# A change to a kernel

A Trainium2 kernel in Tile for eight cores. Each change is traced through the code before it is run; then its result is given, and at the end why.

## The inputs

From the reference program:

~~~python
kernel_name = 'mk_vit_tower_d1_tok_img1024_r4_0c5a11'
~~~

The reference program's inputs, by name, type and shape, before any split over the cores:

~~~text
x: bfloat16 [16, 3, 96, 96]
L0_tok_weight: bfloat16 [256, 768]
L0_tok_class_token: bfloat16 [1, 1, 256]
L0_tok_pos_embedding: bfloat16 [1, 1, 256]
L0_attn_Wqkv: bfloat16 [256, 768]
L0_attn_Wout: bfloat16 [256, 256]
L0_attn_bout: bfloat16 [256]
L0_ffn_w_q: bfloat16 [256, 512]
L0_ffn_w_k: bfloat16 [256, 512]
L0_ffn_w_gate: bfloat16 [256, 64]
L0_ffn_value_experts: bfloat16 [8, 8, 256, 64]
L0_ffn_output_experts: bfloat16 [8, 8, 64, 256]
~~~

## The kernel

This version passes the check below. Parts that the changes do not touch are left out, as marked.

~~~python
import numpy as np
import ml_dtypes
from concourse import bass, mybir
BF = mybir.dt.bfloat16
F32 = mybir.dt.float32
ALU = mybir.AluOpType
ACT = mybir.ActivationFunctionType
AX = mybir.AxisListType
NEG = -1.0e30
MAGIC = 12582912.0
P = 37
T = 74
def input_shard_spec():
    return {"x": (("core_a", "core_b", "hbm"), None, None, None)}
def _consts():
# ... lines 16 to 20 left out
            full[: a.shape[0]] = a
            cols[name] = (off, a.shape[0], a.shape[1])
            off += a.shape[1]
            parts.append(full)
        return np.concatenate(parts, 1).astype(bf), cols
    perm = np.zeros((72, 72))
    for b in range(2):
        for c in range(3):
            for h in range(6):
                for s in range(2):
                    perm[b * 36 + c * 12 + h * 2 + s, (c * 2 + s) * 12 + b * 6 + h] = 1
    a_items = [("perm", perm), ("eye6", np.eye(6)), ("ident", np.eye(128))]
    i2 = np.zeros((P, 128))
    i2[:, :P] = np.eye(P)
    i2[:, 64 : 64 + P] = np.eye(P)
    k = np.arange(P)
    onesb = np.zeros((128, 128))
    onesb[:P, :P] = 1
    onesb[64 : 64 + P, 64 : 64 + P] = 1
    i2x = np.zeros((128, P))
    i2x[:P] = np.eye(P)
    i2x[64 : 64 + P] = np.eye(P)
    swp = np.zeros((128, 128))
    for r in range(128):
        swp[r ^ 1, r] = 1
    sel = np.zeros((2, 128, 128))
    for u in range(2):
        for q in range(128):
            sel[u, 2 * (q % 64) + u, q] = 1
    l2 = np.zeros((2, T))
    l2[0] = 1
    l2[1, 0] = 1
    l2[1, P] = 1
    b_items = [
        ("i2", i2),
        ("mkq", np.where(k[:, None] > k[None, :], NEG, 0.0)),
        ("mqk", np.where(k[None, :] > k[:, None], NEG, 0.0)),
        ("onesb", onesb),
        ("i2x", i2x),
        ("swp", swp),
        ("sel0", sel[0]),
        ("sel1", sel[1]),
        ("l2", l2),
        ("rev", np.tile(8.0 - np.arange(8), (128, 1))),
    ]
    ca, acols = pack(a_items)
    i = np.arange(8, dtype=np.float32)
    theta = np.power(np.float32(10000.0), np.float32(-2.0) * (i - np.float32(1.0)) / np.float32(16)).astype(np.float32)
    ang = np.arange(P, dtype=np.float32)[:, None] * theta[None, :]
    cos, sin = np.cos(ang), np.sin(ang)
    r = np.arange(128)
    pair = (r % 16) // 2
    sgn = np.where(r % 2 == 0, -1.0, 1.0)
    ct = np.tile(cos[:, pair].T, (1, 2))
    st = np.tile((sin[:, pair] * sgn[None, :]).T, (1, 2))
    cs = np.where((r % 32 < 16)[:, None], ct, st)
    cb, bcols = pack(b_items + [("ct", ct), ("st", st), ("cs", cs)])
    return ca, acols, cb, bcols
def kernel(tc, ins, outs):
    nc = tc.nc
    ca_np, acols, cb_np, bcols = _consts()
    ca_d = nc.inline_tensor(ca_np, name="ca_const")
    cb_d = nc.inline_tensor(cb_np, name="cb_const")
    x = ins["x"]
    with (
        tc.sbuf_pool(name="sb", bufs=1) as sb,
        tc.psum_pool(name="ps", bufs=1) as pp,
    ):
      with tc.manual_schedule():
        def ps(name, shape, bank, dt=F32):
            return pp.tile(shape, dt, name=name, offset=bank * 2048)
        def st(name, shape, dt=BF):
            return sb.tile(shape, dt, name=name)
        mm = nc.tensor.matmul
        V_ = nc.vector
        S_ = nc.scalar
        G_ = nc.gpsimd
        X = st("X", [72, 768])
        CA = st("CA", list(ca_np.shape))
        W = st("W", [128, 2, 768])
# ... lines 101 to 108 stand in the diff
        V = st("V", [128, 4, 8, 4, 64])
        V2 = st("V2", [128, 4, 4, 4, 128])
        O = st("O", [128, 32, 256])
        S_.preload_act_table_set("natural_log_exp_and_others")
        dma = nc.sync.dma_start
        tw = ins["L0_tok_weight"].rearrange("(c p) n -> p c n", c=2)
        wor = ins["L0_attn_Wout"].rearrange("(c j r) n -> j r c n", j=4, r=16)
        vr = ins["L0_ffn_value_experts"].rearrange("e h (p c) k -> e p h (c k)", c=4)
        orr = ins["L0_ffn_output_experts"].rearrange("e (g h) k d -> g (h k) e d", h=2)
        Ov = O[:].rearrange("p (g e) d -> p g e d", g=4)
        pc = lambda n: ins[n].rearrange("(p c) n -> p c n", c=2)
# ... lines 120 to 126 stand in the diff
        S_.dma_start(out=W[:, 1], in_=tw[:, 1])
        wz = st("wz", [128, 512])
        V_.memset(wz[:, 0:256].bitcast(F32), 0.0)
        V_.memset(wz[:, 256:512].bitcast(F32), 0.0)
        onef = st("onef", [128, 128], F32)
        G_.memset(onef[:], 1.0)
        ones = st("ones", [128, 128])
# ... lines 134 to 139 stand in the diff
        xTs, sqs = [], []
        for i in range(2):
            xT = st(f"xT{i}", [128, 2, 2, 64])
            G_.memset(xT[:, :, :, 36:64].bitcast(F32), 0.0)
            xTs.append(xT)
            sqs.append(st(f"sq{i}", [128, 2, 2, 64]))
        v1 = st("v1", [128, 272])
        G_.memset(v1[:, 256:272], 0.0)
        G_.memset(Wo[:].bitcast(F32), 0.0)
        dma(out=Wqkv[:], in_=pc("L0_attn_Wqkv"))
        dma(out=CB[:], in_=cb_d[:, :])
        dma(out=R2[0:1, :], in_=ins["L0_tok_pos_embedding"][0])
        dma(out=R2[1:2, :], in_=ins["L0_tok_class_token"][0])
        dma(out=Wq[:], in_=pc("L0_ffn_w_q"))
        load_wo(0)
        load_wo(1)
# ... lines 156 to 163 stand in the diff
        for g in range(4):
            dma(out=Ov[:, g], in_=orr[g])
        def ca(name, rows=None, hi=None):
            o, r, n = acols[name]
            return CA[0 : (rows or r), o : o + (hi or n)]
        def cb(name, rows=None):
            o, r, n = bcols[name]
            return CB[0 : (rows or r), o : o + n]
        ident = ca("ident")
        warm = ps("warm", [128, 512], 5)
        def fill(n, cols=512):
            for _ in range(n):
                mm(warm[:, 0:cols], lhsT=wz[:, 0:128], rhs=wz[:, 0:cols], start=True, stop=True)
        A = st("A", [72, 6])
        X2 = st("X2", [72, 6, 128])
        Xw = X[:].rearrange("r (p w q) -> r w p q", p=8, w=6)
        X2w = X2[:].rearrange("r w (p q) -> r w p q", p=8)
        V_.tensor_reduce(out=A[:], in_=Xw, axis=AX.XY, op=ALU.max, apply_absolute_value=True)
        S_.copy(out=X2w[:, 0:4], in_=Xw[:, 0:4])
        G_.tensor_copy(out=X2w[:, 4:6], in_=Xw[:, 4:6])
        idp = st("idp", [128, 64, 2])
        o = acols["ident"][0]
        for u in range(2):
            r = slice(64 * u, 64 * u + 64)
            G_.tensor_copy(out=idp[r], in_=CA[r, o + 64 * u : o + 64 * u + 64].unsqueeze(2).broadcast_to([64, 64, 2]))
        psA = ps("psA", [6, 72], 3, BF)
        psX = ps("psX", [128, 6, 72], 2, BF)
        psU = ps("psU", [128, 1], 6)
        psW = [ps("psW0", [128, 3, 256], 0, BF), ps("psW1", [128, 3, 256], 1, BF)]
        psB = ps("psB", [128, 2, 6, 12], 4)
        WA = st("WA", [128, 2, 768])
        U16 = mybir.dt.uint16
        def wabs(c):
            V_.tensor_scalar(out=WA[:, c].bitcast(U16), in0=W[:, c].bitcast(U16), scalar1=0x7FFF, scalar2=None, op0=ALU.bitwise_and)
        def wsum(c):
            for g in range(6):
                mm(psU[:], lhsT=WA[:, c, g * 128 : g * 128 + 128], rhs=ones[:, 0:1], start=(c == 0 and g == 0), stop=(c == 1 and g == 5))
        def wtrans(c, gs):
            for g in gs:
                ch, s = g // 2, g % 2
                src = W[:, c, s * 384 : (s + 1) * 384].rearrange("o (n t) -> o t n", t=3)[:, ch]
                nc.tensor.transpose(out=psW[g // 3][:, g % 3, c * 128 : (c + 1) * 128], in_=src, identity=ident)
        fill(6)
        fill(1, 128)
        nc.tensor.transpose(out=psA[:], in_=A[:], identity=ca("perm"))
        for w in range(6):
            nc.tensor.transpose(out=psX[:, w], in_=X2[:, w], identity=ca("perm"))
        wabs(0)
        wtrans(0, range(6))
        M = st("M", [6, 12])
        V_.tensor_reduce(out=M[:], in_=psA[:].rearrange("w (g n) -> w n g", g=6), axis=AX.X, op=ALU.max)
        XS = st("XS", [128, 6, 72])
        S_.copy(out=XS[:], in_=psX[:])
        XTs = st("XTs", [128, 6, 72])
        Ms = st("Ms", [6, 2, 12], F32)
        V_.tensor_scalar(out=Ms[:, 1], in0=M[:], scalar1=1e-8, scalar2=1.0 / 127.0, op0=ALU.max, op1=ALU.mult)
        wabs(1)
        V_.reciprocal(out=Ms[:, 0], in_=Ms[:, 1])
        D = st("D", [6, 2, 6, 12], F32)
        def dexp(u, eng):
            eng.tensor_tensor(
                out=D[:, u], in0=Ms[:, u].unsqueeze(1).broadcast_to([6, 6, 12]),
                in1=ca("eye6").unsqueeze(2).broadcast_to([6, 6, 12]), op=ALU.mult,
            )
        def bcast(u):
            mm(psB[:, u].rearrange("p w n -> p (w n)"), lhsT=onef[0:6, :], rhs=D[:, u].rearrange("r w n -> r (w n)"), start=True, stop=True)
        dexp(0, V_)
        dexp(1, G_)
        V_.tensor_tensor(out=XTs[:], in0=XS[:], in1=XS[:], op=ALU.mult)
        wsum(0)
        wsum(1)
        bcast(0)
        asum = st("asum", [128, 1], F32)
        V_.tensor_copy(out=asum[:], in_=psU[:])
        MS = ps("MS", [128, 512], 2)
        psM2 = MS[:, 0:72]
        psS = ps("psS", [128, 1], 3)[:]
        wtrans(1, range(3))
        mm(psS, lhsT=onef[:], rhs=asum[:], start=True, stop=True)
        wtrans(1, range(3, 6))
        for g in range(6):
            mm(psM2.rearrange("p (w n) -> p w n", w=6), lhsT=ones[:], rhs=XTs[:].rearrange("p w (g n) -> p g w n", g=6)[:, g], start=(g == 0), stop=(g == 5))
        r0 = st("r0", [128, 72], F32)
        th = st("th", [128, 3], F32)
        nw = 1.0 / (256 * 768)
        U32 = mybir.dt.uint32
        Y = st("Y", [128, 6, 72], F32)
        V_.tensor_tensor(
            out=Y[:].rearrange("p g (n w) -> p w g n", w=6),
            in0=XS[:].rearrange("p w (g n) -> p w g n", g=6),
            in1=psB[:, 0].unsqueeze(2).broadcast_to([128, 6, 6, 12]),
            op=ALU.mult,
        )
        V_.tensor_scalar(out=th[:, 0:1], in0=psS, scalar1=0.5 * nw, scalar2=0.5e-5, op0=ALU.mult, op1=ALU.max)
        V_.tensor_scalar(out=th[:, 1:2], in0=psS, scalar1=-0.5 * nw, scalar2=-0.5e-5, op0=ALU.mult, op1=ALU.min)
        V_.tensor_scalar(out=th[:, 2:3], in0=psS, scalar1=0.5 * nw, scalar2=0.5e-5, op0=ALU.mult, op1=ALU.max)
        V_.tensor_scalar(out=th[:, 0:2].bitcast(U32), in0=th[:, 0:2].bitcast(U32), scalar1=1, scalar2=None, op0=ALU.bitwise_or)
        V_.tensor_scalar(out=Y[:], in0=Y[:], scalar1=MAGIC, scalar2=MAGIC - 128.0, op0=ALU.add, op1=ALU.max)
        XTq = st("XTq", [128, 6, 72])
        V_.tensor_scalar(out=XTq[:], in0=Y[:], scalar1=MAGIC + 127.0, scalar2=MAGIC, op0=ALU.min, op1=ALU.subtract)
        WT = st("WT", [128, 3, 256])
        G1 = st("G1", [128, 6, 256])
        G2 = st("G2", [128, 6, 256])
        S_.copy(out=WT[:], in_=psW[0][:])
        S_.activation(out=G1[:, 3:5], in_=psW[1][:, 0:2], func=ACT.Sign, bias=th[:, 1:2])
        S_.activation(out=r0[:], in_=psM2, func=ACT.Ln, scale=1.0 / 768.0, bias=eps6[:, 0:1])
        S_.activation(out=G2[:, 3:5], in_=psW[1][:, 0:2], func=ACT.Sign, bias=th[:, 0:1])
        S_.activation(out=r0[:], in_=r0[:], func=ACT.Exp, scale=-0.5)
        fill(4)
        bcast(1)
        psC = ps("psC", [128, 2, T], 3)
        for c in range(2):
            mm(psC[:, c], lhsT=R2[:].rearrange("r (o c) -> r c o", c=2)[:, c], rhs=cb("l2"), start=True, stop=True)
        hb = st("hb", [128, 2, T])
        h1 = st("h1", [128, 2, T], F32)
        psP = ps("psP", [128, 2, 512], 6)
        def tproj(G, gs, first=False, last=False):
            for g in gs:
                for c in range(2):
                    mm(psP[:, c, 0:72], lhsT=G[:, g].rearrange("p (o c) -> p c o", c=2)[:, c], rhs=XTq[:, g],
                       start=(first and g == gs[0]), stop=(last and g == gs[-1]))
        fill(2)
        V_.tensor_scalar(out=G1[:, 0:3], in0=WT[:], scalar1=th[:, 0:1], scalar2=2.0, op0=ALU.is_gt, op1=ALU.mult)
        V_.tensor_scalar(out=G2[:, 0:3], in0=WT[:], scalar1=th[:, 1:2], scalar2=-2.0, op0=ALU.is_lt, op1=ALU.mult)
        V_.tensor_scalar(out=G1[:, 5], in0=psW[1][:, 2], scalar1=th[:, 0:1], scalar2=2.0, op0=ALU.is_gt, op1=ALU.mult)
        V_.tensor_scalar(out=G2[:, 5], in0=psW[1][:, 2], scalar1=th[:, 1:2], scalar2=-2.0, op0=ALU.is_lt, op1=ALU.mult)
        tproj(G1, (0, 1, 2), first=True)
        tproj(G1, (3, 4))
        tproj(G2, (0, 1, 2))
# ... lines 293 to 311 stand in the diff
            w = Wqkv[:, :, src_off : src_off + 256].rearrange("p c (h r) -> p c h r", h=16)
            if not swap:
                G_.tensor_copy(out=d, in_=w)
            else:
                d = d.rearrange("p c h (i t) -> p c t h i", t=2)
                w = w.rearrange("p c h (i t) -> p c t h i", t=2)
                for c in range(2):
                    for t in range(2):
                        G_.tensor_copy(out=d[:, c, t], in_=w[:, c, 1 - t])
        pad(WX[1], 0, 256, False)
        pad(WX[1], 1, 256, False)
        pad(WX[0], 0, 0, False)
# ... lines 324 to 346 stand in the diff
            psv = ps(f"psvr{i}", [128, T + 1], bank)
            for c in range(2):
                mm(psv[:, 0:T].rearrange("p (b t) -> p b t", b=2), lhsT=oneb[:], rhs=sq[:, c, :, 0:P], start=(c == 0), stop=(c == 1))
            for c in range(2):
                mm(psv[:, T : T + 1], lhsT=sq[:, c].rearrange("p b t -> p (b t)"), rhs=oneb[:, 0:1], start=(c == 0), stop=(c == 1))
            return psv
        def ln_rstd(psv, i):
            rs = st(f"rs{i}", [128, T + 1], F32)
# ... lines 355 to 363 stand in the diff
        fl = lambda t: t[:].rearrange("p m b t -> p m (b t)")
        psK = ps("psK", [128, 4, T], 2)
        psQ = ps("psQ", [128, 4, T], 3)
        psKs = ps("psKs", [128, 4, T], 4)
        def proj(dst, lhs, rhs):
            for m in range(4):
# ... lines 370 to 378 stand in the diff
        qr = st("qr", [128, 4, 2, P])
        kr = st("kr", [128, 4, 2, P])
        m1 = st("m1", [128, 4, 2, P])
# ... lines 382 to 388 stand in the diff
        V_.tensor_tensor(out=fl(qu), in0=psQ[:], in1=rs[:, 0:T].unsqueeze(1).broadcast_to([128, 4, T]), op=ALU.mult)
        V_.tensor_scalar(out=r25[:], in0=rs[:, T : T + 1], scalar1=0.25, scalar2=None, op0=ALU.mult)
# ... lines 391 to 401 stand in the diff
            t = ps(name, [128, 2, 512], bank)
            return t, [t[:, i, 0:148].rearrange("p (m n) -> p m n", m=4) for i in range(2)]
        def init(tv, rhs):
            for v in tv:
                mm(v, lhsT=cb("i2", rows=128), rhs=rhs, start=True, stop=False, skip_group_check=True)
        def scores(tvs, q, k, K, js):
            for c in range(4):
                for j, tv in zip(js, tvs):
                    for b in range(2):
                        mm(tv[b * 64 : b * 64 + P, c], lhsT=k[32 * j : 32 * j + K, c, b], rhs=q[32 * j : 32 * j + K, c, b],
                           start=False, stop=(c == 3 and b == 1), skip_group_check=True)
        def expo(e, i, t):
# ... lines 414 to 419 stand in the diff
        init(suBv, zer)
# ... lines 421 to 443 stand in the diff
            for c in range(4):
                for j in (2 * j2, 2 * j2 + 1):
                    for b in range(2):
                        r = slice(b * 64, b * 64 + P)
                        hd = 4 * c + j
                        mm(psY[32 * j : 32 * j + 32, b, c * P : c * P + P], lhsT=v1[r, 16 * hd : 16 * hd + 32], rhs=er[r, j, c], start=True, stop=True, skip_group_check=True)
        yT = st("yT", [128, 4, 2, P])
        V_.tensor_tensor(
            out=yT[:].rearrange("p c b t -> p b c t"), in0=psY[:, :, 0:148].rearrange("p b (c t) -> p b c t", c=4),
# ... lines 453 to 488 stand in the diff
        key = st("key", [128, 8, 8], F32)
        m8 = st("m8", [128, 8], F32)
        ge = st("ge", [128, 8], F32)
        gm = st("gm", [128, 4, 8, 2])
        q2 = st("q2", [128, 4, 2, P])
        k2 = st("k2", [128, 4, 2, P])
        rb = rs2[:, 0:T].unsqueeze(1).broadcast_to([128, 4, T])
        V_.tensor_reduce(out=ml[:], in_=psG[:], axis=AX.X, op=ALU.max, negate=True)
        V_.tensor_tensor(out=eq[:], in0=psG[:], in1=ml[:].unsqueeze(2).broadcast_to([128, 8, 8]), op=ALU.add)
        V_.scalar_tensor_tensor(out=key[:], in0=eq[:], scalar=0.0, in1=cb("rev").unsqueeze(1).broadcast_to([128, 8, 8]), op0=ALU.is_ge, op1=ALU.mult)
# ... lines 499 to 512 stand in the diff
        GO = st("GO", [128, 32, T])
        ea = st("ea", [128, 2, 4, P])
        rd2 = st("rd2", [128, 2, 148], F32)
        gT = st("gT", [128, T])
        nm = st("nm", [128, 2, 4])
        DD = st("DD", [128, 2, 4, P])
        bt = lambda ap: ap.rearrange("p i (b t) -> p i b t", b=2)
        def values(c, t, aa):
            for a in aa:
                for f in range(4):
# ... lines 523 to 530 stand in the diff
                for rho in range(2):
                    e = exp_of(c * 8 + rho * 4 + i)
                    r = slice(64 * rho, 64 * rho + 64)
                    mm(t[rho][:, i, 0:T], lhsT=Z[r, 2 * e : 2 * e + 2].rearrange("r a k -> r (a k)"), rhs=gT[r], start=True, stop=True, skip_group_check=True)
# ... lines 535 to 614 stand in the diff
                r = slice(b * 64, b * 64 + P)
# ... lines 616 to 644 stand in the diff
        res = st("res", [T, 256])
        S_.copy(out=res[:].rearrange("t (d c) -> t c d", c=2), in_=psR[:])
      every = st("every", [T, 8, 256])
      with tc.collective(replica_groups=[list(range(8))], shared_outs=[every[:]], sems=1) as cc:
          (recv,) = cc.sems
          inc = cc.remote_dma_broadcast_einops(every[:], res[:], remote_sem=recv, repeat="R p f -> S p R f")
          cc.wait_inc(recv, inc, acquire=[every[:]])
      ov = outs[0].rearrange("(r b) t d -> (b t) r d", b=2)
      nc.sync.dma_start(out=ov[:, 0:4], in_=every[:, 0:4])
      S_.dma_start(out=ov[:, 4:8], in_=every[:, 4:8])
~~~

## The check

Each version is built for the chip and then run in the instruction-level simulator with its race detector on. The run must end, and the outputs must be finite and agree with the reference within bounds. A version can fail by a data race, a semaphore race, a deadlock, NaN or inf, wrong values, a read of memory that it has not written, or a refusal by the build. The simulator fills memory that was never written with NaN and refuses most reads of bytes that still belong to an earlier tile. Tile gives a tile its slot at its first write; tiles of one tag take their slots in the order in which the code first writes them, while other ready work may be reordered; a deadlock over slots is found when the kernel is built.

## Change 1, to the kernel above

~~~diff
--- before.py
+++ after.py
@@ -101,8 +101,8 @@
         Wqkv = st("Wqkv", [128, 2, 768])
         R2 = st("R2", [2, 256])
         CB = st("CB", list(cb_np.shape))
-        Wo = st("Wo", [128, 4, 256])
-        Bo = st("Bo", [1, 256])
+        Wo = st("Wo", [128, 5, 256])
+        WoC = st("WoC", [128, 5, 256])
         Wg = st("Wg", [128, 2, 64])
         Wq = st("Wq", [128, 2, 512])
         Wk = st("Wk", [128, 2, 512])
@@ -120,7 +120,7 @@
         def load_v(e):
             dma(out=V[64 * (e % 2) : 64 * (e % 2) + 64, e // 2].rearrange("p h c k -> p h (c k)"), in_=vr[e])
         def load_wo(j):
-            dma(out=Wo[32 * j : 32 * j + 16], in_=wor[j])
+            dma(out=Wo[32 * j : 32 * j + 16, 0:4], in_=wor[j])
         dma(out=X[:], in_=x.rearrange("b c (h s p) w -> (b c h s) (p w)", s=2, p=8))
         S_.dma_start(out=CA[:], in_=ca_d[:, :])
         dma(out=W[:, 0], in_=tw[:, 0])
@@ -134,6 +134,10 @@
         G_.memset(ones[:], 1.0)
         oneb = st("oneb", [128, 128])
         G_.memset(oneb[:], 1.0 / 256)
+        noneb = st("noneb", [128, 128])
+        G_.memset(noneb[:], -1.0 / 256)
+        tpb = st("tpb", [128, 2, T])
+        G_.memset(tpb[:].rearrange("p c (b t) -> p c b t", b=2)[:, :, :, 0:1], 0.0)
         eps6 = st("eps6", [128, 2], F32)
         G_.memset(eps6[:, 0:1], 1e-6)
         G_.memset(eps6[:, 1:2], 1e-5)
@@ -156,8 +160,8 @@
         dma(out=Wk[:], in_=pc("L0_ffn_w_k"))
         load_wo(2)
         load_wo(3)
+        dma(out=Wo[0:1, 4], in_=ins["L0_attn_bout"].rearrange("(o n) -> o n", o=1))
         load_v(0)
-        dma(out=Bo[:], in_=ins["L0_attn_bout"].rearrange("(o n) -> o n", o=1))
         dma(out=Wg[:], in_=pc("L0_ffn_w_gate"))
         for e in range(1, 8):
             load_v(e)
@@ -293,19 +297,26 @@
         tproj(G1, (5,))
         tproj(G2, (3, 4))
         tproj(G2, (5,), last=True)
-        S_.copy(out=h1[:], in_=psC[:])
         S_.copy(out=hb[:], in_=psC[:])
         dq = st("dq", [128, 72], F32)
         V_.scalar_tensor_tensor(
-            out=dq[:].rearrange("p (n w) -> p w n", w=6), in0=psB[:, 1], scalar=th[:, 2:3],
-            in1=r0[:].rearrange("p (w n) -> p w n", w=6), op0=ALU.mult, op1=ALU.mult,
+            out=dq[:].rearrange("p (n w) -> p n w", w=6), in0=psB[:, 1], scalar=th[:, 2:3],
+            in1=r0[:].rearrange("p (w n) -> p n w", w=6), op0=ALU.mult, op1=ALU.mult,
         )
+        psm0 = ps("psm0", [128, 2, 512], 0)
+        for c in range(2):
+            mm(psm0[:, c, 0:T], lhsT=R2[:].rearrange("r (o c) -> r c o", c=2)[:, c], rhs=cb("l2"), start=True, stop=False)
+            for c2 in range(2):
+                mm(psm0[:, c, 0:T], lhsT=noneb[:], rhs=hb[:, c2], start=False, stop=False)
         fill(2)
-        tp = st("tp", [128, 2, 72], F32)
-        V_.tensor_tensor(out=tp[:], in0=psP[:, :, 0:72], in1=dq[:].unsqueeze(1).broadcast_to([128, 2, 72]), op=ALU.mult)
         pv = lambda t: t[:].rearrange("p c (b t) -> p c b t", b=2)[:, :, :, 1:P]
-        tpv = tp[:].rearrange("p c (b t) -> p c b t", b=2)
-        V_.tensor_tensor(out=pv(hb), in0=tpv, in1=pv(h1), op=ALU.add)
+        dqv = dq[:].rearrange("p (b t) -> p b t", b=2).unsqueeze(1).broadcast_to([128, 2, 2, 36])
+        pPv = psP[:, :, 0:72].rearrange("p c (b t) -> p c b t", b=2)
+        for c in range(2):
+            V_.tensor_tensor(out=pv(tpb)[:, c], in0=pPv[:, c], in1=dqv[:, c], op=ALU.mult)
+        for c2 in range(2):
+            for c in range(2):
+                mm(psm0[:, c, 0:T], lhsT=noneb[:], rhs=tpb[:, c2], start=False, stop=(c2 == 1))
         WX = [st(f"WX{i}", [128, 2, 4, 4, 32]) for i in range(2)]
         def pad(dst, half, src_off, swap):
             d = dst[:].rearrange("p c m j (f r) -> p c f (m j) r", f=2)[:, :, half]
@@ -324,23 +335,23 @@
         pad(WX[0], 1, 0, True)
         Z = st("Z", [128, 64, 64])
         G_.tensor_copy(out=Z[:].bitcast(F32), in_=idp[:].bitcast(F32).broadcast_to([128, 64, 32]))
-        gv = st("gv", [128, 32, T])
-        gs = st("gs", [128, 16, 2, 64])
-        G_.memset(gs[:].rearrange("p i b t -> p (i b) t")[:, :, 36:64].bitcast(F32), 0.0)
+        gv = st("gv", [128, 32, 2, 64])
+        G_.memset(gv[:].rearrange("p i b t -> p (i b) t")[:, :, 36:64].bitcast(F32), 0.0)
         for a in range(4):
             for u in range(2):
                 G_.tensor_copy(
                     out=V2[:, a].bitcast(F32).rearrange("p c f (u k) -> p c f u k", u=2)[:, :, :, u],
                     in_=V[:, a].bitcast(F32).rearrange("p (c u) f k -> p c u f k", u=2)[:, :, u],
                 )
-        def ln_center(h, i, bank):
-            psm = ps(f"psm{i}", [128, T], bank)
-            for c in range(2):
-                mm(psm[:], lhsT=oneb[:], rhs=h[:, c], start=(c == 0), stop=(c == 1))
-            V_.tensor_tensor(
-                out=xTs[i][:, :, :, 0:P], in0=h[:].rearrange("p c (b t) -> p c b t", b=2),
-                in1=psm[:].rearrange("p (b t) -> p b t", b=2).unsqueeze(1).broadcast_to([128, 2, 2, P]), op=ALU.subtract,
-            )
+        wom = st("wom", [128, 5], F32)
+        junk = st("junk", [128, 256])
+        for m in range(5):
+            S_.activation(out=junk[:], in_=Wo[:, m], func=ACT.Copy, scale=1.0 / 256, accum_out=wom[:, m : m + 1])
+        def center_wo(ms):
+            for m in ms:
+                V_.tensor_scalar(out=WoC[:, m], in0=Wo[:, m], scalar1=wom[:, m : m + 1], scalar2=None, op0=ALU.subtract)
+        def ln_center(a, b, i):
+            V_.tensor_tensor(out=xTs[i][:, :, :, 0:P], in0=a, in1=b, op=ALU.add)
             V_.tensor_tensor(out=sqs[i][:], in0=xTs[i][:], in1=xTs[i][:], op=ALU.mult)
         def ln_var(i, bank):
             sq = sqs[i]
@@ -355,9 +366,9 @@
             S_.activation(out=rs[:], in_=psv[:], func=ACT.Ln, bias=eps6[:, 1:2])
             S_.activation(out=rs[:], in_=rs[:], func=ACT.Exp, scale=-0.5)
             return rs
+        bt4 = lambda ap: ap.rearrange("p c (b t) -> p c b t", b=2)
         fill(2)
-        ln_center(hb, 0, 0)
-        V_.tensor_tensor(out=pv(h1), in0=tpv, in1=pv(h1), op=ALU.add)
+        ln_center(bt4(psm0[:, :, 0:T]), bt4(tpb[:]), 0)
         xT = xTs[0]
         xTf = [xT[:, c].rearrange("p b t -> p (b t)") for c in range(2)]
         xTt = [xT[:, c, :, 0:P] for c in range(2)]
@@ -370,9 +381,9 @@
                 for c in range(2):
                     mm(dst[:, m].rearrange("p (b t) -> p b t", b=2), lhsT=lhs(m, c), rhs=rhs[c], start=(c == 0), stop=(c == 1))
         wx = lambda W_: (lambda m, c: W_[:, c, m].rearrange("p j r -> p (j r)"))
-        fill(2)
+        fill(1)
         proj(psK, wx(WX[1]), xTt)
-        psvr0 = ln_var(0, 1)
+        psvr0 = ln_var(0, 0)
         proj(psQ, wx(WX[0]), xTt)
         qu = st("qu", [128, 4, 2, P])
         ku = st("ku", [128, 4, 2, P])
@@ -382,7 +393,7 @@
         m2 = st("m2", [128, 4, 2, P])
         r25 = st("r25", [128, 1], F32)
         tab = lambda n: cb(n).unsqueeze(1).broadcast_to([128, 4, T])
-        S_.copy(out=fl(ku), in_=psK[:])
+        V_.tensor_copy(out=fl(ku), in_=psK[:])
         rs = ln_rstd(psvr0, 0)
         mm(psKs[:], lhsT=cb("swp"), rhs=fl(ku), start=True, stop=True)
         V_.tensor_tensor(out=fl(m1), in0=fl(ku), in1=tab("ct"), op=ALU.mult)
@@ -391,11 +402,6 @@
         V_.tensor_tensor(out=fl(m2), in0=psKs[:], in1=tab("st"), op=ALU.mult)
         V_.tensor_tensor(out=kr[:], in0=m1[:], in1=m2[:], op=ALU.add)
         V_.tensor_tensor(out=fl(qr), in0=fl(qu), in1=tab("cs"), op=ALU.mult)
-        fill(2)
-        psV = ps("psV", [128, 256], 2)
-        for c in range(2):
-            mm(psV[:], lhsT=xTf[c], rhs=Wqkv[:, c, 512:768], start=(c == 0), stop=(c == 1))
-        S_.activation(out=v1[:, 0:256], in_=psV[:], func=ACT.Copy, scale=rs[:, T : T + 1])
         zer = wz[:, 0:148].rearrange("p (m n) -> p m n", m=4)
         mask = cb("mkq", rows=128).unsqueeze(1).broadcast_to([128, 4, P])
         def pair(name, bank):
@@ -414,6 +420,10 @@
             S_.activation(out=e[:, 2 * i : 2 * i + 2].rearrange("p j m n -> p j (m n)"), in_=t[:, :, 0:148], func=ACT.Exp, scale=r25[:])
         eu = st("eu", [128, 4, 4, P])
         er = st("er", [128, 4, 4, P])
+        tp = st("tp", [128, 2, 72], F32)
+        V_.tensor_tensor(out=tp[:], in0=psP[:, :, 0:72], in1=dq[:].unsqueeze(1).broadcast_to([128, 2, 72]), op=ALU.mult)
+        V_.tensor_copy(out=h1[:], in_=psC[:])
+        V_.tensor_tensor(out=pv(h1), in0=tp[:].rearrange("p c (b t) -> p c b t", b=2), in1=pv(h1), op=ALU.add)
         suA, suAv = pair("suA", 6)
         suB, suBv = pair("suB", 0)
         init(suAv, zer)
@@ -421,23 +431,27 @@
         scores(suAv + suBv, qu, ku, 16, range(4))
         expo(eu, 0, suA)
         expo(eu, 1, suB)
+        psV = ps("psV", [128, 256], 4)
+        for c in range(2):
+            mm(psV[:], lhsT=xTf[c], rhs=Wqkv[:, c, 512:768], start=(c == 0), stop=(c == 1))
         srA, srAv = pair("srA", 2)
         init(srAv, mask)
         scores(srAv, qr, kr, 32, (0, 1))
         expo(er, 0, srA)
+        V_.tensor_scalar(out=v1[:, 0:256], in0=psV[:], scalar1=rs[:, T : T + 1], scalar2=None, op0=ALU.mult)
         srB, srBv = pair("srB", 6)
         init(srBv, mask)
         scores(srBv, qr, kr, 32, (2, 3))
         expo(er, 1, srB)
+        center_wo(range(5))
         psD = ps("psD", [128, 2, 512], 0)
         for j in range(4):
             for b in range(2):
                 r = slice(b * 64, b * 64 + P)
                 mm(psD[32 * j : 32 * j + 32, b, 0:148], lhsT=ones[r, 0:32], rhs=eu[r, j].rearrange("p m n -> p (m n)"), start=True, stop=True, skip_group_check=True)
         rd = st("rd", [128, 2, 148], F32)
-        V_.reciprocal(out=rd[:, 0], in_=psD[:, 0, 0:148])
-        S_.activation(out=rd[:, 1], in_=psD[:, 1, 0:148], func=ACT.Ln)
-        S_.activation(out=rd[:, 1], in_=rd[:, 1], func=ACT.Exp, scale=-1.0)
+        S_.activation(out=rd[:], in_=psD[:, :, 0:148], func=ACT.Ln)
+        S_.activation(out=rd[:], in_=rd[:], func=ACT.Exp, scale=-1.0)
         psY = ps("psY", [128, 2, 512], 2)
         fill(1)
         for j2 in range(2):
@@ -453,36 +467,34 @@
             in1=rd[:].rearrange("p b (c t) -> p b c t", c=4), op=ALU.mult,
         )
         psO = ps("psO", [128, 2, 512], 6)
-        for c in range(2):
-            mm(psO[:, c, 0:T], lhsT=Bo[:].rearrange("r (o c) -> r c o", c=2)[:, c], rhs=ones[0:1, 0:T], start=True, stop=False)
+        def outproj(dst, W_):
+            for c in range(2):
+                lhs = lambda ap: ap.rearrange("p (o c) -> p c o", c=2)[:, c]
+                mm(dst[:, c, 0:T], lhsT=lhs(W_[0:1, 4]), rhs=ones[0:1, 0:T], start=True, stop=False)
+                for m in range(4):
+                    mm(dst[:, c, 0:T], lhsT=lhs(W_[:, m]), rhs=yT[:, m].rearrange("p b t -> p (b t)"), start=False, stop=(m == 3))
         fill(3)
-        for c in range(2):
-            for m in range(4):
-                mm(psO[:, c, 0:T], lhsT=Wo[:, m].rearrange("p (o c) -> p c o", c=2)[:, c], rhs=yT[:, m].rearrange("p b t -> p (b t)"), start=False, stop=(m == 3))
-        hb2 = st("hb2", [128, 2, T])
-        h2 = st("h2", [128, 2, T], F32)
-        V_.tensor_tensor(out=hb2[:], in0=psO[:, :, 0:T], in1=h1[:], op=ALU.add)
+        outproj(psO, WoC)
         fill(2)
-        ln_center(hb2, 1, 0)
+        ln_center(bt4(psO[:, :, 0:T]), xTs[0][:, :, :, 0:P], 1)
         x2 = xTs[1]
         x2f = [x2[:, c].rearrange("p b t -> p (b t)") for c in range(2)]
         x2t = [x2[:, c, :, 0:P] for c in range(2)]
-        psG = ps("psG", [128, 8, 8], 1)
+        psG = ps("psG", [128, 8, 8], 4)
         psq = ps("psq", [128, 4, T], 2)
         psk = ps("psk", [128, 4, T], 3)
-        psx = ps("psx", [128, 4, T], 5)
-        fill(2)
+        psx = ps("psx", [128, 4, T], 0)
         for c in range(2):
             mm(psG[:], lhsT=x2f[c], rhs=Wg[:, c], start=(c == 0), stop=(c == 1))
         for f in range(4):
             mm(psx[:, f].rearrange("p (b t) -> p b t", b=2), lhsT=cb(f"sel{f // 2}"), rhs=x2t[f % 2], start=True, stop=True)
-        psvr1 = ln_var(1, 4)
+        psvr1 = ln_var(1, 1)
         proj(psq, lambda m, c: Wq[:, c, m * 128 : (m + 1) * 128], x2t)
         proj(psk, lambda m, c: Wk[:, c, m * 128 : (m + 1) * 128], x2t)
         x4 = st("x4", [128, 4, T])
         rs2 = st("rs2", [128, T + 1], F32)
+        S_.copy(out=x4[:], in_=psx[:])
         S_.activation(out=rs2[:], in_=psvr1[:], func=ACT.Ln, bias=eps6[:, 1:2])
-        S_.copy(out=x4[:], in_=psx[:])
         S_.activation(out=rs2[:], in_=rs2[:], func=ACT.Exp, scale=-0.5)
         ml = st("ml", [128, 8], F32)
         eq = st("eq", [128, 8, 8], F32)
@@ -499,14 +511,12 @@
         V_.tensor_reduce(out=m8[:], in_=key[:], axis=AX.X, op=ALU.max)
         V_.tensor_tensor(out=eq[:], in0=key[:], in1=m8[:].unsqueeze(2).broadcast_to([128, 8, 8]), op=ALU.is_equal)
         S_.activation(out=ge[:], in_=ml[:], func=ACT.Exp, scale=rs2[:, T : T + 1])
-        S_.activation(out=ge[:], in_=ge[:], func=ACT.Ln, bias=onef[:, 0:1])
-        S_.activation(out=ge[:], in_=ge[:], func=ACT.Exp, scale=-1.0)
         V_.tensor_tensor(out=fl(q2), in0=psq[:], in1=rb, op=ALU.mult)
+        V_.tensor_scalar(out=ge[:], in0=ge[:], scalar1=1.0, scalar2=None, op0=ALU.add)
+        V_.reciprocal(out=ge[:], in_=ge[:])
         V_.tensor_tensor(out=gm[:].rearrange("p c e t -> p c t e"), in0=eq[:].rearrange("p (c t) e -> p c t e", t=2), in1=ge[:].rearrange("p (c t) -> p c t", t=2).unsqueeze(3).broadcast_to([128, 4, 2, 8]), op=ALU.mult)
         V_.tensor_tensor(out=fl(k2), in0=psk[:], in1=rb, op=ALU.mult)
-        V_.tensor_tensor(out=h2[:], in0=psO[:, :, 0:T], in1=h1[:], op=ALU.add)
         exp_of = lambda i: i // 8 * 8 + 2 * (i % 4) + i // 4 % 2
-        vt = st("vt", [128, 32, T])
         gB = st("gB", [128, 32, T])
         vals = st("vals", [128, 4, 128])
         oT = st("oT", [128, 4, 2, P])
@@ -523,8 +533,6 @@
                     for rho in range(2):
                         mm(t[:, 4 * rho + a, 0:T], lhsT=V2[64 * rho : 64 * rho + 64, a, c, f],
                            rhs=x4[64 * rho : 64 * rho + 64, f], start=(f == 0), stop=(f == 3), skip_group_check=True)
-        def vevac(eng, c, t):
-            eng(out=vt[:, 8 * c : 8 * c + 8], in_=t[:, :, 0:T])
         def gates(c):
             t = [ps(f"psgb{c}{rho}", [128, 4, 128], 4 + rho) for rho in range(2)]
             for i in range(4):
@@ -535,80 +543,72 @@
             for rho in range(2):
                 i0 = c * 8 + rho * 4
                 S_.copy(out=gB[:, i0 : i0 + 4], in_=t[rho][:, :, 0:T])
-        def gated(c, rho, eng):
-            i0 = c * 8 + rho * 4
-            eng.tensor_tensor(out=gv[:, i0 : i0 + 4], in0=vt[:, i0 : i0 + 4], in1=gB[:, i0 : i0 + 4], op=ALU.mult)
-        def gsum(c, eng):
-            i0 = c * 8
-            eng.tensor_tensor(out=gs[:, 4 * c : 4 * c + 4, :, 0:P], in0=bt(gv[:, i0 : i0 + 4]), in1=bt(gv[:, i0 + 4 : i0 + 8]), op=ALU.add)
-        def esum(c):
-            psE = ps(f"psE{c}", [128, 128], c % 2)
-            for i in range(4):
-                mm(psE[:], lhsT=gs[:, 4 * c + i].rearrange("p b t -> p (b t)"), rhs=ident, start=(i == 0), stop=(i == 3))
+        def gated(c, t):
+            for rho in range(2):
+                i0 = c * 8 + rho * 4
+                V_.tensor_tensor(out=gv[:, i0 : i0 + 4, :, 0:P], in0=bt(t[:, 4 * rho : 4 * rho + 4, 0:T]), in1=bt(gB[:, i0 : i0 + 4]), op=ALU.mult)
+        def esum(c, bank):
+            psE = ps(f"psE{c}", [128, 128], bank)
+            for i in range(8):
+                mm(psE[:], lhsT=gv[:, 8 * c + i].rearrange("p b t -> p (b t)"), rhs=ident, start=(i == 0), stop=(i == 7))
             S_.activation(out=vals[:, c], in_=psE[:], func=ACT.Copy, scale=rs2[:, T : T + 1])
         pso = {}
         def attend(c):
-            pso[c] = ps(f"pso{c}", [128, 2, 512], (6, 2)[c % 2])
+            pso[c] = ps(f"pso{c}", [128, 2, 512], (6, 0)[c % 2])
             for p in range(2):
                 for b in range(2):
                     r = slice(b * 64, b * 64 + P)
                     mm(pso[c][64 * p : 64 * p + 64, b, 0:P], lhsT=vals[r, c, 64 * p : 64 * p + 64], rhs=ea[r, p, c], start=True, stop=True, skip_group_check=True)
-        def combine(c, eng):
+        def combine(c):
             V_.tensor_tensor(out=oT[:, c], in0=pso[c][:, :, 0:P], in1=rd2[:, :, c * P : c * P + P], op=ALU.mult)
-            eng.tensor_tensor(out=GO[:, c * 8 : c * 8 + 8], in0=gB[:, c * 8 : c * 8 + 8], in1=oT[:, c].rearrange("p b t -> p (b t)").unsqueeze(1).broadcast_to([128, 8, T]), op=ALU.mult)
+        def spread(c, i0, i1, eng):
+            eng.tensor_tensor(out=GO[:, c * 8 + i0 : c * 8 + i1], in0=gB[:, c * 8 + i0 : c * 8 + i1], in1=oT[:, c].rearrange("p b t -> p (b t)").unsqueeze(1).broadcast_to([128, i1 - i0, T]), op=ALU.mult)
         def project(c):
             for u in range(2):
                 for i in range(8 * c, 8 * c + 8):
-                    mm(psF[:, u], lhsT=O[:, exp_of(i)].rearrange("p (d c) -> p c d", c=2)[:, u], rhs=GO[:, i], start=(i == 0), stop=(i == 31), skip_group_check=True)
+                    mm(psF[:, u], lhsT=O[:, exp_of(i)].rearrange("p (d c) -> p c d", c=2)[:, u], rhs=GO[:, i], start=False, stop=(i == 31), skip_group_check=True)
         vp = lambda c, bank: ps(f"psvt{c}", [128, 8, 128], bank)
-        t0 = vp(0, 0)
+        t0 = vp(0, 6)
         values(0, t0, range(4))
-        vevac(S_.copy, 0, t0)
-        t1 = vp(1, 6)
-        values(1, t1, (0, 1))
+        t1 = vp(1, 0)
+        values(1, t1, range(4))
         psGT = ps("psGT", [128, 2, 64], 4)
         for u in range(2):
             mm(psGT[64 * u : 64 * u + 64].rearrange("p b t -> p (b t)"), lhsT=gm[:].rearrange("p c e t -> p (c e t)"), rhs=ident, start=True, stop=True, skip_group_check=True)
-        values(1, t1, (2, 3))
         S_.copy(out=gT[:].rearrange("p (b t) -> p b t", b=2), in_=psGT[:, :, 0:P])
-        vevac(V_.tensor_copy, 1, t1)
-        gates(0)
-        gated(0, 0, V_)
-        gated(0, 1, V_)
-        gsum(0, V_)
-        t2 = vp(2, 0)
-        values(2, t2, range(4))
-        vevac(S_.copy, 2, t2)
         ss = ps("ss", [128, 2, 512], 2)
         sv = lambda p, o: ss[:, p, o : o + 148].rearrange("p (m n) -> p m n", m=4)
-        for o, m, lhs, rhs in ((0, "mqk", q2, k2), (148, "mkq", k2, q2)):
+        def sinit(o, m):
             for p in range(2):
                 mm(sv(p, o), lhsT=cb("i2", rows=128), rhs=cb(m, rows=128).unsqueeze(1).broadcast_to([128, 4, P]), start=True, stop=False, skip_group_check=True)
+        def sdot(o, lhs, rhs):
             for c in range(4):
                 for p in range(2):
                     for b in range(2):
                         mm(sv(p, o)[b * 64 : b * 64 + P, c], lhsT=lhs[64 * p : 64 * p + 64, c, b], rhs=rhs[64 * p : 64 * p + 64, c, b],
                            start=False, stop=(o == 0 and c == 3 and b == 1), skip_group_check=True)
+        sinit(0, "mqk")
+        gates(0)
+        sdot(0, q2, k2)
         V_.tensor_reduce(out=nm[:], in_=ss[:, :, 0:148].rearrange("p f (m n) -> p f m n", m=4), axis=AX.X, op=ALU.max, negate=True)
         G_.tensor_tensor(
             out=DD[:].rearrange("p f c n -> p (f c) n"), in0=cb("i2x").unsqueeze(1).broadcast_to([128, 8, P]),
             in1=nm[:].rearrange("p f c -> p (f c)").unsqueeze(2).broadcast_to([128, 8, P]), op=ALU.mult,
         )
         gates(1)
-        gated(1, 0, V_)
-        gated(1, 1, V_)
-        gsum(1, V_)
-        t3 = vp(3, 6)
-        values(3, t3, range(4))
-        esum(0)
+        sinit(148, "mkq")
+        sdot(148, k2, q2)
+        gated(0, t0)
+        t2 = vp(2, 6)
+        values(2, t2, range(4))
         for p in range(2):
             mm(sv(p, 148), lhsT=cb("onesb"), rhs=DD[:, p], start=False, stop=True, skip_group_check=True)
+        gates(2)
         S_.activation(out=ea[:].rearrange("p f m n -> p f (m n)"), in_=ss[:, :, 148:296], func=ACT.Exp, scale=0.125)
-        vevac(V_.tensor_copy, 3, t3)
-        gates(2)
-        esum(1)
-        gated(2, 0, G_)
-        gated(2, 1, V_)
+        gated(1, t1)
+        t3 = vp(3, 0)
+        values(3, t3, range(4))
+        gates(3)
         psd = ps("psd", [128, 2, 512], 2)
         for p in range(2):
             for b in range(2):
@@ -616,29 +616,37 @@
                 mm(psd[64 * p : 64 * p + 64, b, 0:148], lhsT=ones[r, 0:64], rhs=ea[r, p].rearrange("p m n -> p (m n)"), start=True, stop=True, skip_group_check=True)
         S_.activation(out=rd2[:], in_=psd[:, :, 0:148], func=ACT.Ln)
         S_.activation(out=rd2[:], in_=rd2[:], func=ACT.Exp, scale=-1.0)
-        gates(3)
+        esum(0, 4)
+        esum(1, 5)
+        gated(2, t2)
         attend(0)
+        gated(3, t3)
+        esum(2, 2)
+        esum(3, 3)
         attend(1)
-        gsum(2, V_)
-        gated(3, 0, V_)
-        gated(3, 1, V_)
-        gsum(3, V_)
-        combine(0, V_)
-        esum(2)
-        esum(3)
-        combine(1, V_)
+        combine(0)
+        combine(1)
+        spread(0, 0, 8, V_)
         psFt = ps("psF", [128, 2, 512], 4)
         psF = psFt[:, :, 0:T]
-        project(0)
+        for c in range(2):
+            lhs = lambda ap: ap.rearrange("p (o c) -> p c o", c=2)[:, c]
+            mm(psF[:, c], lhsT=lhs(Wo[0:1, 4]), rhs=ones[0:1, 0:T], start=True, stop=False)
+            for m in range(4):
+                mm(psF[:, c], lhsT=lhs(Wo[:, m]), rhs=yT[:, m].rearrange("p b t -> p (b t)"), start=False, stop=False)
         attend(2)
         attend(3)
-        combine(2, V_)
+        project(0)
+        combine(2)
+        spread(1, 0, 8, V_)
         project(1)
-        combine(3, V_)
+        combine(3)
+        spread(2, 0, 8, V_)
         project(2)
+        spread(3, 0, 8, V_)
         project(3)
         resT = st("resT", [128, 2, T])
-        V_.tensor_tensor(out=resT[:], in0=psF, in1=h2[:], op=ALU.add)
+        V_.tensor_tensor(out=resT[:], in0=psF, in1=h1[:], op=ALU.add)
         psR = ps("psR", [T, 2, 128], 6, BF)
         for u in range(2):
             nc.tensor.transpose(out=psR[:, u], in_=resT[:, u], identity=ident)
~~~

### Trace

1. Hunks in diff order.
- Allocation: `Wo` becomes [128,5,256], `WoC` is new, `Bo` is removed. `load_wo` fills `0:4` and the bias goes to `Wo[0:1, 4]`.
- New constants: `noneb` (-1/256) and `tpb` [128,2,74], with column 0 of each batch zeroed.
- Token section: the early `h1` copy is removed, `dq` is re-ordered, `psm0` is new on banks 0-1, and `tpb` replaces the early `tp` product and the add into `hb`.
- `gv` becomes [128,32,2,64]; `gs` and `vt` go. `wom`, `junk` and `center_wo` are new; `ln_center` takes two operands.
- `psvr0` moves to bank 0. `ku` evacuation moves to Vector. `psV` moves to bank 4 and later. `tp` and `h1` move behind the rope code.
- `rd` uses Ln/Exp on both halves. `outproj` uses `WoC`. `psG` goes to bank 4, `psx` to 0, `psvr1` to 1.
- The expert section is rescheduled over banks 0 to 7. `psF` is opened by the out-projection, and the final add uses `h1`.

2. `Wo`. `G_.memset(Wo[:].bitcast(F32), 0.0)` covers all five planes before the DMAs. Plane 4 then has only row 0 nonzero, and planes 0-3 hold 16 of each 32 rows. Is `WoC` complete before `outproj(psO, WoC)`? `center_wo(range(5))` writes every plane, and `wom` gets columns 0 to 4 from `accum_out`. With scale 1/256 over 256 columns this is the row mean. Zero rows remain zero.

3. `psm0`. Two 2048-byte halves are banks 0 and 1. For c=0 and c=1 the `R2` matmul has start=True, each in its own bank. Two `noneb` terms subtract mean(`hb`), and c2=0,1 subtract mean(`tpb`), with stop at c2=1. Each `first_mm` clears only its own bank, as the Trainium skill's PSUM page states. `fill(2)` uses bank 5. The sum `psm0 + tpb` is the centred hidden state. It has one PSUM input and one SBUF input, which is legal.

4. `dq`, with shapes by hand. `psB = ps("psB", [128, 2, 6, 12], 4)`, so `psB[:, 1]` is [128,6,12] in w, n order. `bcast` confirms this with `"p w n -> p (w n)"`.
- Before: out `"p (n w) -> p w n"` with w=6 is [128,6,12], `in1` is [128,6,12], and `in0` is [128,6,12]. All agree.
- After: out `"p (n w) -> p n w"` is [128,12,6], and `in1` `"p (w n) -> p n w"` is [128,12,6]. `in0=psB[:, 1]` is unchanged, [128,6,12].

5. Does anything close that mismatch? No line rearranges `psB`. The count of 72 agrees, but the dimensions 6,12 against 12,6 do not. Elsewhere the Vector operands are brought to the same shape with care, as in `Y[:].rearrange("p g (n w) -> p w g n", w=6)` beside `psB[:, 0].unsqueeze(2).broadcast_to([128, 6, 6, 12])`.

6. If the operands were walked flat instead, output position k = 6n+w would take `in0` position k, meaning w'=k//12 and n'=k%12. k=0 is right. k=1 (n=0, w=1) takes w'=0, n'=1. k=36 (n=6, w=0) takes w'=3, n'=0. k=71 is right. Nearly every patch would get another patch's quantisation scale, which feeds `tpb` and `tp`. So this line is refused when built, or else gives wrong values.

7. `tpb` path. `pPv` is [128,2,2,36]; sliced at c it is [128,2,36], and `dqv[:, c]` is [128,2,36]. `pv(tpb)[:, c]` is columns 1 to 36, and column 0 is the memset zero. All 74 columns are written.

8. The moved `h1` read. `V_.tensor_copy(out=h1[:], in_=psC[:])` now follows the `qr`/`kr` work. `psC = ps("psC", [128, 2, T], 3)` occupies bytes 6144 to 6735. `psQ = ps("psQ", [128, 4, T], 3)` occupies 6144 to 7327. `proj(psQ, wx(WX[0]), xTt)` stands before the copy, as does the Vector read of `psQ` into `qu`.

9. Could another order save step 8? The code is under `tc.manual_schedule()`. The Vector read of `psQ` precedes the `psC` copy on the same engine. If `psQ` waited for the last access of `psC`, the wait would be circular; if it did not, the copy would read bytes now belonging to `psQ`. This is a second fault, and it stands on either reading.

10. The late `psP` read. `tp` reads banks 6-7 before `suA` (bank 6) is first written by `init(suAv, zer)`. This one is in order.

11. Bank moves. `psV` on bank 4 follows `psKs`, read by `m2`. `psvr0` on bank 0 follows the Vector read of `psm0`; `suB` on 0-1 follows `ln_rstd`. `psx` on 0 and `psvr1` on 1 follow `psD`, read by the Ln. `psG` on 4 follows `psV`.

12. Second norm. `psO` from centred weights plus `xTs[0]` is centred, and `xTs[1]` is a different tile, so the `x2` input is sound. The `ge` change to add 1 and reciprocal gives 1/(1+exp), the same function.

13. Expert section. `t0` on banks 6-7 is read by `gated(0, t0)` before `t2` takes 6. `t1` on 0-1 is read before `t3`. `esum(2, 2)` and `esum(3, 3)` follow the `rd2` read of `psd`. `pso0` on 6-7 comes after `gated(2, t2)`, and `pso1` on 0-1 after `gated(3, t3)`. `gv` padding 36:64 is zeroed and 0:37 written. `psF` on 4-5 follows both `esum` evacuations; its first matmul per bank has start=True and `project` has start=False throughout.

14. Ranking. The `dq` operands disagree when that instruction is created, before slots are assigned or anything runs. The `psC`/`psQ` overlap comes after it, as a stale-tile read or a circular wait. Permuted scales would show only if both earlier points were tolerated. The forecast is that the build refuses the `scalar_tensor_tensor` of `dq` for its [128,6,12] operand beside [128,12,6].

Verdict before the run: the build refuses it (chance of passing: 4 in 100).

### Result

The version deadlocked.

~~~text
concourse.bass_interp.DeadlockException: Deadlock detected!
Tile psQ_361 (needed by I-377, InstMatmult from kernel.py::382) is waiting for a slot of tag 'offset=6144 bytes=2048 bufs=1 align_bytes=32' of pool 'ps' (bufs=1); all of that tag's slots are held by psC_274.
If the tiles on a line above must be live at the same time, raise bufs= for their tag or give some of them another tag.
If tiles on the same bytes must be live at the same time, give one of them other bytes, for example with offset= or a larger ring window.
Core 0, ins I-378, InstMatmult from kernel.py::382 deadlocked waiting for instruction I-377, InstMatmult from kernel.py::382 to start in instruction I-378
Core 0, ins I-379, InstMatmult from kernel.py::382 deadlocked waiting for instruction I-378, InstMatmult from kernel.py::382 to start in instruction I-379
Core 0, ins I-383, InstMatmult from kernel.py::382 deadlocked waiting for instruction I-378, InstMatmult from kernels/tile_own_2
~~~

## Why change 1 failed

Another version passed the same check. Against the failing version:

~~~diff
--- before.py
+++ after.py
@@ -300,8 +300,8 @@
         S_.copy(out=hb[:], in_=psC[:])
         dq = st("dq", [128, 72], F32)
         V_.scalar_tensor_tensor(
-            out=dq[:].rearrange("p (n w) -> p n w", w=6), in0=psB[:, 1], scalar=th[:, 2:3],
-            in1=r0[:].rearrange("p (w n) -> p n w", w=6), op0=ALU.mult, op1=ALU.mult,
+            out=dq[:].rearrange("p (n w) -> p w n", w=6), in0=psB[:, 1], scalar=th[:, 2:3],
+            in1=r0[:].rearrange("p (w n) -> p w n", w=6), op0=ALU.mult, op1=ALU.mult,
         )
         psm0 = ps("psm0", [128, 2, 512], 0)
         for c in range(2):
@@ -314,6 +314,7 @@
         pPv = psP[:, :, 0:72].rearrange("p c (b t) -> p c b t", b=2)
         for c in range(2):
             V_.tensor_tensor(out=pv(tpb)[:, c], in0=pPv[:, c], in1=dqv[:, c], op=ALU.mult)
+        V_.tensor_copy(out=h1[:], in_=psC[:])
         for c2 in range(2):
             for c in range(2):
                 mm(psm0[:, c, 0:T], lhsT=noneb[:], rhs=tpb[:, c2], start=False, stop=(c2 == 1))
@@ -369,6 +370,9 @@
         bt4 = lambda ap: ap.rearrange("p c (b t) -> p c b t", b=2)
         fill(2)
         ln_center(bt4(psm0[:, :, 0:T]), bt4(tpb[:]), 0)
+        tp = st("tp", [128, 2, 72], F32)
+        V_.tensor_tensor(out=tp[:], in0=psP[:, :, 0:72], in1=dq[:].unsqueeze(1).broadcast_to([128, 2, 72]), op=ALU.mult)
+        V_.tensor_tensor(out=pv(h1), in0=tp[:].rearrange("p c (b t) -> p c b t", b=2), in1=pv(h1), op=ALU.add)
         xT = xTs[0]
         xTf = [xT[:, c].rearrange("p b t -> p (b t)") for c in range(2)]
         xTt = [xT[:, c, :, 0:P] for c in range(2)]
@@ -420,10 +424,6 @@
             S_.activation(out=e[:, 2 * i : 2 * i + 2].rearrange("p j m n -> p j (m n)"), in_=t[:, :, 0:148], func=ACT.Exp, scale=r25[:])
         eu = st("eu", [128, 4, 4, P])
         er = st("er", [128, 4, 4, P])
-        tp = st("tp", [128, 2, 72], F32)
-        V_.tensor_tensor(out=tp[:], in0=psP[:, :, 0:72], in1=dq[:].unsqueeze(1).broadcast_to([128, 2, 72]), op=ALU.mult)
-        V_.tensor_copy(out=h1[:], in_=psC[:])
-        V_.tensor_tensor(out=pv(h1), in0=tp[:].rearrange("p c (b t) -> p c b t", b=2), in1=pv(h1), op=ALU.add)
         suA, suAv = pair("suA", 6)
         suB, suBv = pair("suB", 0)
         init(suAv, zer)
@@ -566,7 +566,7 @@
         def project(c):
             for u in range(2):
                 for i in range(8 * c, 8 * c + 8):
-                    mm(psF[:, u], lhsT=O[:, exp_of(i)].rearrange("p (d c) -> p c d", c=2)[:, u], rhs=GO[:, i], start=False, stop=(i == 31), skip_group_check=True)
+                    mm(psF[:, u], lhsT=O[:, exp_of(i)].rearrange("p (d c) -> p c d", c=2)[:, u], rhs=GO[:, i], start=False, stop=(i == 31))
         vp = lambda c, bank: ps(f"psvt{c}", [128, 8, 128], bank)
         t0 = vp(0, 6)
         values(0, t0, range(4))
~~~

`psC` and `psQ` are both placed at `bank * 2048` with bank 3. `psC` is [128,2,74] in F32, 592 bytes from 6144. `psQ` is [128,4,74], 1184 bytes from 6144. The message shows one slot there (`offset=6144 bytes=2048 bufs=1`), held by `psC_274` and wanted by `psQ_361` at I-377.

The change moved the last read of `psC`, `V_.tensor_copy(out=h1[:], in_=psC[:])`, behind the rope code. It now follows `V_.tensor_tensor(out=fl(qu), in0=psQ[:], ...)` on the Vector queue, which the Trainium skill's PSUM page calls strict FIFO, and the code runs under `tc.manual_schedule()`. So `psQ` waits for `psC` to be released, the release waits for the `h1` copy, the copy stands behind the `qu` read, and that read waits for `psQ`. The message names the first link; the rest follows from the code. The rule, from the message, is that a tile on held bytes waits until the holder is released.

Before the change, `S_.copy(out=h1[:], in_=psC[:])` stood ahead of `proj(psQ, ...)` and protected this.

The repair deletes the late copy and places it straight after the `tpb` products, ahead of `psQ`. That removes the cycle rather than silencing the check.

On a chip. The build stops while the instructions are being ordered, so no program exists and nothing reaches a chip.

The trace in hindsight. Step 14 went wrong. It took the `dq` operands, [128,12,6] beside [128,6,12], as refused when the instruction is created. The mismatch that step 5 found is real; only its words that no line rearranges `psB` are too wide, since `bcast` flattens `psB[:, u]` as a matmul output, which leaves the `dq` operand as it is. No printed line says that equal counts in different shapes are refused, and the message shows the build past that line, at slots.

Step 6 recounts correctly: 6n+w equals 12w+n only at k=0 and k=71. Misplaced scales are therefore the likely effect of the `dq` line, not run. The passing version does not have it: it writes `"p (n w) -> p w n"` and `"p (w n) -> p w n"` again.

Steps 8 and 9 found the real fault, with right byte ranges, but step 9 left the choice between a circular wait and a stale read open, and step 14 ranked it second. The given rule that a tile gets its slot at its first write, with the `psC` read still to come, makes `psQ` wait; the `qu` read ahead of the copy closes the circle.

To carry over. When a read of a PSUM tile is moved later under a fixed schedule, list the next tile at the same offset and check that no reader of that tile stands ahead of the moved read on the same engine. A shape mismatch with equal element counts should not be forecast as a refusal without a rule that says so.
